# A change to a kernel

A Trainium2 kernel in Tile. Each change is traced through the code before it is run; then its result is given, and at the end why.

## The inputs

From the reference program:

~~~python
kernel_name = 'mk_adj_resnorm_d4_adj_512_239d31'
~~~

The reference program's inputs, by name, type and shape:

~~~text
x: float32 [3327, 512]
adj: int32 [3327, 3327]
L0_gnn_W: float32 [8, 512, 64]
L0_gnn_a1: float32 [8, 64]
L0_gnn_a2: float32 [8, 64]
L1_gnn_W_self: float32 [512, 512]
L1_gnn_b_self: float32 [512]
L1_gnn_W_nb: float32 [512, 512]
L1_gnn_b_nb: float32 [512]
L1_gnn_W_comb: float32 [1024, 512]
L1_gnn_b_comb: float32 [512]
L2_gnn_W_nb: float32 [512, 512]
L2_gnn_b_nb: float32 [512]
L2_gnn_W_line: float32 [512, 512]
L2_gnn_b_line: float32 [512]
L3_gnn_W: float32 [4, 128, 128]
L3_gnn_a: float32 [4, 256]
~~~

## The kernel

This version passes the check below. Parts that the changes do not touch are left out, as marked.

~~~python
from contextlib import ExitStack
import concourse.bass as bass
import concourse.tile as tile
from concourse import mybir
from concourse.masks import make_identity
from concourse._compat import with_exitstack
F32 = mybir.dt.float32
BF16 = mybir.dt.bfloat16
FP8 = mybir.dt.float8e4
F32R = mybir.dt.float32r
I32 = mybir.dt.int32
I8 = mybir.dt.int8
# ... lines 13 to 19 left out
DRAM = bass.MemoryType.DRAM
P = 128
# ... lines 22 to 48 left out
):
    nc = tc.nc
    N, D = x.shape
    NB = (N + P - 1) // P
    NP = NB * P
    LAST = N - (NB - 1) * P
    DC = D // P
    def row(src, n, rows=P):
        return bass.AP(tensor=src.tensor, offset=src.offset, ap=[[0, rows], [1, n]])
    const = ctx.enter_context(tc.tile_pool(name="const", bufs=1))
    dram = ctx.enter_context(tc.tile_pool(name="dram", bufs=1, space=DRAM))
# ... lines 60 to 120 left out
        for c0 in range(0, n, P):
# ... lines 122 to 127 left out
    def gat(lname, src, dst, H, OUT, load_weights, first):
        FUSED = OUT < P
        M = OUT + 1 if FUSED else OUT
        HM = H * M
        with ExitStack() as lay:
# ... lines 133 to 144 left out
            with tc.tile_pool(name=lname + "pw", bufs=1) as wp, \
                    tc.tile_pool(name=lname + "px", bufs=3) as xp, \
                    tc.tile_pool(name=lname + "pp", bufs=2, space=PSUM) as ps:
# ... lines 148 to 154 left out
                for b in range(NB):
# ... lines 156 to 160 left out
                    xt = xp.tile([P, DC, P], F32, name="xt")
# ... lines 162 to 166 left out
                    for c in range(DC):
                        nc.tensor.matmul(pf, xt[:, c, :], wa[:, c, :], start=c == 0, stop=c == DC - 1)
                    nc.vector.tensor_copy(f[:, :, b], pf)
                    if first:
                        wb = xp.tile([P, H, M], F32, name="wb")
                        nc.vector.tensor_copy(wb[:, :, :OUT], pw)
                        if FUSED:
                            nc.gpsimd.memset(wb[:, :, OUT:M], 1.0)
# ... lines 175 to 179 left out
            with ExitStack() as pa:
                one = pa.enter_context(tc.tile_pool(name=lname + "a1", bufs=1))
                two = pa.enter_context(tc.tile_pool(name=lname + "a2", bufs=2))
                ps = pa.enter_context(tc.tile_pool(name=lname + "ap", bufs=4, space=PSUM))
# ... lines 184 to 186 left out
                for b in range(NB):
                    ab = two.tile([P, NP], I32, name="ab")
                    load_adj(ab, b)
                    mneg = one.tile([P, NP], BF16, name="mneg", bufs=1 if first else 2)
                    if first:
# ... lines 192 to 202 left out
                        for q0 in range(0, NB, 8):
# ... lines 204 to 207 left out
                            nc.scalar.activation(ct[:, q0 * P:(q0 + n) * P],
                                                 pc[:, :n, :].rearrange("p q i -> p (q i)"),
                                                 AF.Identity, bias=minus1)
# ... lines 211 to 217 left out
            with tc.tile_pool(name=lname + "s", bufs=2) as sp, \
                    tc.tile_pool(name=lname + "sp", bufs=2, space=PSUM) as ps:
# ... lines 220 to 224 left out
                columns_to_rows(ps, sp, uv_d, uv.rearrange("p h s b -> p (h s b)"), H * 2 * NB)
                if first:
                    cols = sp.tile([P, 3, NB], F32, name="cols")
                    nc.vector.tensor_scalar(cols[:, 0, :], deg, 0.0, None, ALU.is_equal)
# ... lines 229 to 232 left out
                    columns_to_rows(ps, sp, rows_d, cols.rearrange("p s b -> p (s b)"), 3 * NB)
            with ExitStack() as pm:
                one = pm.enter_context(tc.tile_pool(name=lname + "m1", bufs=1))
                two = pm.enter_context(tc.tile_pool(name=lname + "m2", bufs=2))
                tp = pm.enter_context(tc.tile_pool(name=lname + "mt", bufs=4))
                fin = pm.enter_context(tc.tile_pool(name=lname + "mf", bufs=2))
# ... lines 239 to 244 left out
                with tc.tile_pool(name=lname + "cp", bufs=1, space=PSUM) as ps:
# ... lines 246 to 252 left out
                ps = pm.enter_context(tc.tile_pool(name=lname + "mp", bufs=2, space=PSUM))
                G = 512 // M
                for b0, nb in chunks(7):
                    W = nb * P
# ... lines 257 to 262 left out
                    for h in range(H):
# ... lines 264 to 268 left out
                        if not FUSED:
                            den = ps.tile([1, 2, 512], F32, name="den", bufs=1)
                        for j in range(NB):
                            t = tp.tile([P, 7 * P], F32, name="t")
                            tw = t[:, :W]
                            t3 = tw.rearrange("p (b i) -> p b i", i=P)
                            nc.scalar.activation(tw, ur[:, 1, :W], AF.Identity, bias=af2[:, h, j:j + 1])
                            nc.vector.scalar_tensor_tensor(tw, ur[:, 0, :W], f[:, H + h, j:j + 1], tw,
                                                           ALU.add, ALU.max)
                            nc.vector.scalar_tensor_tensor(t3, cc[:, :nb, j, :], BIG, t3, ALU.mult, ALU.min)
                            nc.scalar.activation(tw, tw, AF.Exp)
                            for s in range(2):
                                nc.tensor.matmul(acc[:M, s, :hw], wh[:, j, h * M:(h + 1) * M],
# ... lines 282 to 286 left out
                        for s in range(2):
                            nc.tensor.matmul(acc[:M, s, :hw], colsum[:, h * M:(h + 1) * M],
                                             empty[:, s * hw:(s + 1) * hw], start=False, stop=True)
                        ot = two.tile([P, 7 * P], F32, name="ot")
                        nc.scalar.copy(ot[:M, :W].rearrange("p (s i) -> p s i", s=2), acc[:M, :, :hw])
                        rden = two.tile([P, 7, 1], F32, name="rden")
                        if not FUSED:
# ... lines 294 to 297 left out
                            nc.scalar.copy(dr[:, :W].rearrange("p (s i) -> p s i", s=2), den[:, :, :hw])
# ... lines 299 to 302 left out
                        for q0 in range(0, nb, G):
                            n = min(G, nb - q0)
                            pt = ps.tile([P, G, M], F32, name="pt", tag="tr")
                            for q in range(n):
                                nc.tensor.transpose(pt[:, q, :], ot[:M, (q0 + q) * P:(q0 + q + 1) * P],
                                                    ident[:M, :M])
                            if FUSED:
                                nc.vector.reciprocal(rden[:, q0:q0 + n], pt[:, :n, OUT:M])
                            nc.vector.tensor_mul(hb[:, q0:q0 + n, h, :], pt[:, :n, :OUT],
                                                 rden[:, q0:q0 + n].to_broadcast([P, n, OUT]))
                    for q in range(nb):
# ... lines 314 to 322 left out
                        layernorm_store(fin, e, b0 + q, dst)
    def aggregate(lname, src, dst, edge, rrow, load_weights, dense):
        with ExitStack() as lay:
            one = lay.enter_context(tc.tile_pool(name=lname + "1", bufs=1))
            two = lay.enter_context(tc.tile_pool(name=lname + "2", bufs=2))
            three = lay.enter_context(tc.tile_pool(name=lname + "3", bufs=3))
            fin = lay.enter_context(tc.tile_pool(name=lname + "f", bufs=2))
            pa = lay.enter_context(tc.tile_pool(name=lname + "pa", bufs=1, space=PSUM))
            ps = lay.enter_context(tc.tile_pool(name=lname + "ps", bufs=2, space=PSUM))
# ... lines 332 to 335 left out
            for b0, nb in chunks(4):
                W = nb * P
# ... lines 338 to 349 left out
                at = two.tile([P, DC, 4 * P], F32, name="at")
                for c in range(DC):
                    nc.vector.tensor_mul(at[:, c, :W], acc[:, c, :W], rr[:, :W])
                xt = two.tile([P, DC, 4 * P], F32, name="xt")
                for c in range(DC):
# ... lines 355 to 357 left out
                    nc.scalar.copy(xt[:, c, :W], pt[:, :W])
                dense(one, fin, ps, weights, b0, nb, at, xt, xr, dst)
    def transposed_weight(one, two, ps, src, name):
        wt = one.tile([P, DC, D], F32, name=name)
        raw = two.tile([P, DC, D], F32, name="raw", bufs=1)
        nc.sync.dma_start(raw, src.rearrange("(c p) d -> p c d", p=P))
        for c in range(DC):
# ... lines 365 to 367 left out
            nc.scalar.copy(wt[:, c, :], pt)
        return wt
    def l0_weights(wp, xp):
        H, _, OUT = l0_w.shape
# ... lines 372 to 375 left out
        for s, src in enumerate((l0_a1, l0_a2)):
# ... lines 377 to 381 left out
    def l1_weights(one, two, ps):
        ws = one.tile([P, DC, D], F32, name="ws")
        nc.sync.dma_start(ws, l1_w_self.rearrange("(c p) o -> p c o", p=P))
        wn = one.tile([P, DC, D], F32, name="wn")
        nc.sync.dma_start(wn, l1_w_nb.rearrange("(c p) o -> p c o", p=P))
# ... lines 387 to 394 left out
        return ws, wn, wc, bc, bs
    def l1_dense(one, fin, ps, weights, b0, nb, at, xt, xr, dst):
        ws, wn, wc, bc, bs = weights
        W = nb * P
        comb = one.tile([P, 2 * DC, 4 * P], F32, name="comb")
        for s, (w, v) in enumerate(((ws, xt), (wn, at))):
            for o in range(DC):
# ... lines 402 to 405 left out
                nc.scalar.activation(comb[:, s * DC + o, :W], pt[:, :W], AF.Identity, bias=bs[:, s, o:o + 1])
        for q in range(nb):
# ... lines 408 to 414 left out
            layernorm_store(fin, y, b0 + q, dst)
# ... lines 416 to 418 left out
    def l2_weights(one, two, ps):
        wn = transposed_weight(one, two, ps, l2_w_nb, "wn")
# ... lines 421 to 425 left out
        return wn, wl, bn, bl
    def l2_dense(one, fin, ps, weights, b0, nb, at, xt, xr, dst):
        wn, wl, bn, bl = weights
        for q in range(nb):
            z = []
            for name, w, bias, v in (("xj", wn, bn, at), ("xi", wl, bl, xt)):
# ... lines 432 to 438 left out
                z.append(zz)
# ... lines 440 to 442 left out
            layernorm_store(fin, y, b0 + q, dst)
    aggregate("l2", xs_d[1], xs_d[2], l2_edge, 2, l2_weights, l2_dense)
    def l3_weights(wp, xp):
        H, K, OUT = l3_w.shape
# ... lines 447 to 457 left out
        for c in range(4):
            for s in range(4):
                part, at = table[c][s]
                nc.vector.tensor_copy(w[:, c, :, s * Q:(s + 1) * Q], part[:, :, at, :])
# ... lines 462 to 472 left out
GROUP = 4
SPAN = 10
LATE = 10
DENSE0 = 12
DENSE = 2
AHEAD = 2
# ... lines 479 to 485 stand in the diff
        self.cuts, self.room, self.K, self.rounds, self.at = cuts, room, K, rounds, at
        L = self.L = -(-room // P)
        self.idx = pool.tile([P, L], U32, name=f"idx{name}")
        self.dst = pool.tile([P, L], BF16, name=f"dst{name}")
        self.nmid = pool.tile([P, 1], F32, name=f"nmid{name}")
    def places(self, c):
        return min(P, self.room - c * P)
class Banks:
    def __init__(self, rest, **pools):
        self.rest, self.pools, self.shared = rest, pools, {}
    def tile(self, *args, **kw):
        tag = kw.pop("tag", kw["name"])
        tag = self.shared.get(tag, tag)
        return self.pools.get(tag, self.rest).tile(*args, tag=tag, **kw)
class Ring:
    def __init__(self, width, *tiles):
        self.parts = [t[:, :t.shape[1] // width * width].rearrange("p (n w) -> p n w", w=width) for t in tiles]
        self.part, self.at, self.live = 0, 0, []
    def ahead(self):
        return self.parts[self.part].shape[1] - self.at
    def take(self, g):
        if self.at + g > self.parts[self.part].shape[1]:
            self.part, self.at = (self.part + 1) % len(self.parts), 0
        part, at = self.part, self.at
        self.at += g
        assert all(part != q or at + g <= a or a + n <= at for q, a, n in self.live)
        self.live.append((part, at, g))
        return self.parts[part][:, at:at + g, :]
    def done(self):
        self.live.pop(0)
class Stages:
    def __init__(self):
        self.live = []
    def add(self, stages):
        self.live.append(stages)
    def step(self):
        for stages in list(self.live):
            if next(stages, self) is self:
# ... lines 524 to 529 left out
def sparse_path(ctx, tc, flag_i, x, adj, l0_w, l0_a1, l0_a2, l1_w_self, l1_b_self, l1_w_nb, l1_b_nb,
                l1_w_comb, l1_b_comb, l2_w_nb, l2_b_nb, l2_w_line, l2_b_line, l3_w, l3_a, out):
    nc = tc.nc
    N, D = x.shape
    NB = (N + P - 1) // P
    NP = NB * P
    LAST = N - (NB - 1) * P
    DC = D // P
    HW = NP // 2
    assert LAST == P - 1 and NB % 2 == 0
    def row(src, n, rows=P):
        return bass.AP(tensor=src.tensor, offset=src.offset, ap=[[0, rows], [1, n]])
    def pool_in(lay, name, bufs=1, **kw):
        return lay.enter_context(tc.tile_pool(name=name, bufs=bufs, reuse_waits="tile", **kw))
    const = pool_in(ctx, "s_const")
    dram = ctx.enter_context(tc.tile_pool(name="s_dram", bufs=1, space=DRAM))
    keep = pool_in(ctx, "s_keep")
    order = [*range(1, FIRST + 1), 0, *range(FIRST + 1, NB)]
    lists = []
    for b in range(NB):
        parts = HEAVY if b == 0 else ((0, SEGMENTS[b], CAPS[b], SLOTS[b], SEGMENTS[b], 1),)
        total = parts[-1][1]
        lists.append([])
        for q, (s0, s1, room, K, n, rounds) in enumerate(parts):
            cuts = [int(NP * ((s0 + (s1 - s0) * s / n) / total) ** 2) // 2 * 2 for s in range(n + 1)]
            cuts = [c for i, c in enumerate(cuts) if i in (0, n) or c >= 8 * rounds]
            lists[b].append(EdgeList(keep, f"{b}_{q}", cuts, room, K, rounds, sum(map(len, lists)) - 0))
    NL = sum(map(len, lists))
# ... lines 558 to 581 left out
    lane1 = iota("lane1", P, BF16, 1, 1, 0)
# ... lines 583 to 590 left out
    before = const.tile([P, P], BF16, name="before")
# ... lines 592 to 601 left out
        nc.gpsimd.memset(dl[:, 0, 0:1], 0.5)
        nc.gpsimd.memset(dl[0:1, 0, 0:1], 0.5 + P / 2)
        nc.gpsimd.memset(dl[:, 1, 0:1], 0.0)
    point5 = const.tile([P, 1], F32, name="point5")
    nc.gpsimd.memset(point5, 0.5)
    H0, _, OUT0 = l0_w.shape
# ... lines 608 to 616 stand in the diff
    def store(dst_d, b, t, shift=0):
        for p0, p1 in rows_of(b):
            nc.sync.dma_start(dst_d[shift + b * P + p0:shift + b * P + p1, :], t[p0:p1])
    def load(t, src_d, b):
        if b == NB - 1:
            nc.gpsimd.memset(t[96:P, :], 0.0)
        for p0, p1 in rows_of(b):
            nc.sync.dma_start(t[p0:p1], src_d[b * P + p0:b * P + p1, :])
    def transposed(pool, ps, src, xsum=None, b=0):
# ... lines 626 to 628 left out
        xt = pool.tile([P, DC, P], F32, name="xt")
        if xsum is None:
            nc.scalar.copy(xt, pt)
            return xt
        n = LAST if b == NB - 1 else P
        for c in range(DC):
            nc.scalar.activation(xt[:, c, :n], pt[:, c, :n], AF.Identity, accum_out=xsum[:, c, b:b + 1])
        if n < P:
            nc.scalar.copy(xt[:, :, n:], pt[:, :, n:])
        return xt
    def times(ps, xt, w):
        po = ps.tile([P, D], F32, name="po")
        for c in range(DC):
            nc.tensor.matmul(po, xt[:, c, :], w[:, c], start=c == 0, stop=c == DC - 1)
        return po
# ... lines 644 to 649 left out
    def rstd(fin, mv):
        for _ in range(AHEAD):
# ... lines 652 to 675 left out
    def pieces(t3, t, src=None):
        src = t if src is None else src
        nc.scalar.copy(t3[:, 0], src)
        yield
        nc.vector.tensor_sub(t, src, t3[:, 0])
        yield
        nc.scalar.copy(t3[:, 1], t)
        yield
        nc.vector.tensor_sub(t3[:, 2], t, t3[:, 1])
    def scaled(o, y, mv, rs):
        nc.vector.tensor_scalar(o, y, mv[:, 0:1], rs, ALU.subtract, ALU.mult)
    def scaled_by_act(o, y, fin, mv, rs):
        nm = fin.tile([P, 1], F32, name="nm")
        nc.vector.scalar_tensor_tensor(nm, mv[:, 0:1], -1.0, rs, ALU.mult, ALU.mult)
        nc.scalar.activation(o, y, AF.Identity, bias=nm, scale=rs)
    def structure(big, mid, ps, m0):
# ... lines 692 to 703 left out
        def masks(b, ab):
            ms = []
            for s in range(2):
                m = m0[:, s * HW:(s + 1) * HW] if b == 0 else big.tile([P, HW], BF16, name="m", bufs=2)
                nc.scalar.activation(m, ab[s], AF.Sign, accum_out=half[:, s, b:b + 1])
                ms.append(m)
# ... lines 710 to 712 left out
        for k, b in enumerate(order):
# ... lines 714 to 718 left out
            if many:
                nc.vector.tensor_add(deg[:, b:b + 1], half[:, 0, b:b + 1], half[:, 1, b:b + 1])
                lone = mid.tile([P, 1], F32, name="lone")
                nc.vector.tensor_scalar(lone, deg[:, b:b + 1], 0.0, None, ALU.is_equal)
            for q, l in enumerate(lists[b]):
# ... lines 724 to 730 left out
                for s in range(len(cuts) - 1):
# ... lines 732 to 737 left out
                    if s == (len(cuts) - 1) // 2:
                        if q == 0 and ab is not None:
# ... lines 740 to 753 left out
                elif q == 0:
# ... lines 755 to 764 left out
                nc.scalar.activation(here, p1[:, 0:1], AF.Identity, bias=point5, scale=-1.0)
                nc.scalar.copy(start, p1[:, 0:1])
                nc.scalar.copy(sl[:, 0:1], p1[:, 0:1])
                nc.scalar.activation(l.nmid, p1[:, 1:2], AF.Identity, bias=ones[:, 0:1])
# ... lines 769 to 772 left out
                nc.scalar.copy(dl[:, 0, 1:1 + K + 1], p2[:, :K + 1])
                nc.vector.tensor_sub(dl[:, 1, 1:1 + K + 1], p2[:, :K + 1], dl[:, 0, 1:1 + K + 1])
                W = K + 2
                G = min(SPAN, 512 // W)
                for c0 in range(0, L, G):
                    g = min(G, L - c0)
                    u = mid.tile([P, g * P], BF16, name="u")
                    nc.scalar.activation(u, place[:, c0 * P:(c0 + g) * P], AF.Sign, bias=here)
# ... lines 781 to 787 left out
                    nc.scalar.copy(vc[:, :g * W], pv[:, :g * W])
# ... lines 789 to 791 left out
                    nc.vector.tensor_sub(off[:, :, 0], pos[:, c0:c0 + g], v[:, :, 1])
                    eq = mid.tile([P, g, K], I16, name="eq")
                    nc.vector.tensor_tensor(eq, slot[:, None, :K].to_broadcast([P, g, K]),
                                            off.to_broadcast([P, g, K]), ALU.is_equal)
                    nc.vector.tensor_mul(eq, eq, v[:, :, 2:])
                    with nc.allow_low_precision(reason="whole numbers below 4096"):
                        nc.vector.tensor_reduce(l.idx[:, c0:c0 + g], eq, AX.X, ALU.add)
                    nc.vector.scalar_tensor_tensor(l.dst[:, c0:c0 + g], l.idx[:, c0:c0 + g], 0.0, v[:, :, 0],
                                                   ALU.is_gt, ALU.mult)
            yield k
    def groups(ring, blocks=range(NB)):
        for b in blocks:
            at = 0
            for l in lists[b]:
                c0 = 0
                while c0 < l.L:
                    left = l.L - c0
                    g = -(-left // -(-left // GROUP))
                    if 1 < ring.ahead() < g:
                        g = ring.ahead()
                    yield b, l, c0, g, at
                    c0 += g
                    at += g
    def gather(ring, table, l, c0, g):
        t = ring.take(g)
        for c in range(g):
            m = l.places(c0 + c)
            nc.gpsimd.indirect_dma_start(
                out=t[:m, c, :], out_offset=None, in_=table[:, :],
                in_offset=bass.IndirectOffsetOnAxis(ap=l.idx[:m, c0 + c:c0 + c + 1], axis=0))
        return t
    def kept(sall, b, at, g):
        return None if sall is None or b == 0 else sall[:, first[b] + at:first[b] + at + g, :]
    def select(pool, which, c0, g, dtype=F32, s=None):
        kw = {} if s is None else dict(saturate=False)
        s = pool.tile([P, GROUP, P], dtype, name="sel") if s is None else s
        nc.vector.tensor_tensor(s[:, :g, :], lane1[:, None, :].to_broadcast([P, g, P]),
                                which[:, c0:c0 + g, None].to_broadcast([P, g, P]), ALU.is_equal, **kw)
        return s
    class Gat:
        def __init__(self, name, table, H, OUT, w, k):
            self.table, self.H, self.OUT, self.w, self.k = table, H, OUT, w, k
            self.M = OUT + 2
# ... lines 835 to 838 left out
        def products(self, ps, xt):
            pw = []
            for s in range(2):
                pw.append(ps.tile([P, self.w.shape[3]], F32, name="po"))
                for c in range(DC):
                    nc.tensor.matmul(pw[s], xt[:, c, :], self.w[:, c, s, :], start=c == 0, stop=c == DC - 1)
            return pw
        def write(self, b, pool, pw):
            H, OUT = self.H, self.OUT
            hh = H // 2
            tb = pool.tile([P, H, self.M], F32, name="tg")
            for s in range(2):
                by_head = pw[s].rearrange("p (h m) -> p h m", h=hh)
                nc.scalar.copy(tb[:, s * hh:(s + 1) * hh, :], by_head[:, :, 1:])
                nc.scalar.copy(self.fall[:, :2 * H, b].rearrange("p (k t h) -> p k t h", k=2, t=2)[:, :, s, :],
                               by_head[:, :, 0:OUT + 2:OUT + 1].rearrange("p h k -> p k h"))
            store(self.table, b, tb.rearrange("p h m -> p (h m)"), 2)
        def finish(self, pool, ps):
            H, OUT = self.H, self.OUT
            mean = pool.tile([1, H, self.M], F32, name="mean")
# ... lines 859 to 889 left out
            if self.k:
                wide = self.factors(pool, bc, f2)
            sh = pool.tile([P, H, NB], F32, name="sh")
            nc.vector.tensor_tensor(sh, f1, bc[:, :H, None].to_broadcast([P, H, NB]), ALU.add)
# ... lines 894 to 898 left out
            for _ in pieces(self.own, self.fall[:, H:, :]):
                pass
            sp = pool.tile([P, H], F32, name="sp")
            nc.vector.tensor_add(sp, bc[:, :H], bc[:, H:2 * H])
            mxs = mx[:, 0:1]
            nc.vector.tensor_reduce(mxs, sp, AX.X, ALU.max)
            if self.k:
                nc.vector.tensor_tensor(mxs, mxs, wide, ALU.max)
            nc.vector.tensor_scalar(spread[:, self.k:self.k + 1], mxs, RANGE, None, ALU.is_gt)
        def factors(self, pool, bc, f2):
# ... lines 909 to 917 left out
            nc.vector.tensor_scalar(self.up, f2, most[:, 0:1], None, ALU.subtract)
            nc.vector.tensor_scalar(self.low, f2, GAT_ALPHA, most[:, 0:1], ALU.mult, ALU.subtract)
            for t in (self.up, self.low):
                nc.scalar.activation(t, t, AF.Exp)
            wide = pool.tile([P, 1], F32, name="wide")
# ... lines 923 to 929 stand in the diff
            for h in range(H):
                nc.vector.tensor_scalar(dg[:, h, :], ident, self.fall[:, h, 0:1], None, ALU.mult)
            pf = ps.tile([P, H * P], F32, name="pf", tag="pg")
            nc.tensor.matmul(pf, ones, dg.rearrange("p h i -> p (h i)"), start=True, stop=True)
            f1 = pool.tile([P, H, P], F32, name="f1b", bufs=1)
            nc.scalar.activation(f1, pf.rearrange("p (h i) -> p h i", i=P), AF.Exp, scale=1.0 - GAT_ALPHA)
            pl = ps.tile([P, H * P], F32, name="pl", tag="pg")
# ... lines 937 to 943 stand in the diff
            for s in range(2):
                nc.tensor.matmul(acc[s], lone, G[0:1, s * hh:(s + 1) * hh, :], start=True, stop=False)
# ... lines 946 to 952 stand in the diff
                    masks[0] = mp.tile([P, 4, P], F32, name="mk")
                    n = min(4, NB - c)
                    nc.scalar.activation(masks[0][:, :n, :], row0[:, c:c + n, :], AF.Identity)
                mask = masks[0]
                wt = pool.tile([P, H, P], F32, name="wt")
                for h in range(H):
                    nc.vector.tensor_scalar(wt[:m, h, :], f1[:m, h, :], self.up[:m, h, c:c + 1],
                                            self.low[:m, h, c:c + 1], ALU.mult, ALU.max)
                nc.vector.tensor_mul(wt[:m], wt[:m], mask[:m, c % 4, None, :].to_broadcast([m, H, P]))
                nc.scalar.copy(G[:m, :, OUT], ones[:m, :H])
                yield
                for h in range(H):
                    nc.tensor.matmul(acc[h // hh][:, h % hh, :OUT + 1], wt[:m, h, :], G[:m, h, :OUT + 1],
                                     start=False, stop=h % hh == hh - 1 and c == NB - 1)
                if c == NB - 1:
                    done(0, acc)
            for c in range(NB):
                yield unit(c)
        def group(self, item, pools, accs, done, sall=None):
            b, l, c0, g, at = item
            ring, sp, pacc, pone = pools
            H, OUT, M = self.H, self.OUT, self.M
            hh = H // 2
            G = gather(ring, self.table, l, c0, g)
            m = l.places(c0 + g - 1)
            for p0 in range(m, P, 32):
                nc.scalar.copy(G[p0:p0 + 32, g - 1].rearrange("p (h m) -> p h m", m=M)[:, :, OUT:],
                               zeros[p0:p0 + 32, :2 * H].rearrange("p (h s) -> p h s", s=2))
            far = sp.tile([P, GROUP * P], I16, name="far")
            nc.scalar.activation(far[:, :g * P], place[:, c0 * P:(c0 + g) * P], AF.Abs, bias=l.nmid, scale=2.0)
            yield
            have = kept(sall, b, at, g)
            ds = sp.tile([P, GROUP * P], BF16, name="ds")
# ... lines 986 to 988 left out
            pe = pg[:, :GROUP * 2 * H].rearrange("p (c s h) -> p c s h", c=GROUP, s=2)
            w = pg[:, GROUP * 2 * H:GROUP * 3 * H].rearrange("p (c h) -> p c h", c=GROUP)
# ... lines 991 to 994 left out
            S = sp.tile([P, GROUP, P], F32, name="sel")
            if have is None:
# ... lines 997 to 1000 left out
            sc = sp.tile([P, GROUP, 2, H], F32, name="sc")
            Gh = G.rearrange("p c (h m) -> p c h m", m=M)
# ... lines 1003 to 1006 left out
            if have is None:
                nc.scalar.copy(S[:, :g], turned[:, :g * P].rearrange("p (c i) -> p c i", i=P))
            else:
                nc.scalar.activation(S[:, :g], have, AF.Identity)
            yield
            Gc = G.rearrange("p c (h m) -> p (c h) m", m=M)
            nc.vector.tensor_mul(Gc[:, :, :OUT], Gc[:, :, :OUT],
                                 w[:, :g].rearrange("p c (h o) -> p (c h) o", o=1).to_broadcast([P, g * H, OUT]))
            yield
            if at == 0:
                accs[b] = [pacc.tile([P, hh, M], F32, name="acc") for s in range(2)]
            for c in range(g):
                m = l.places(c0 + c)
                for s in range(2):
                    nc.tensor.matmul(accs[b][s], S[:m, c, :], G[:m, c, s * hh * M:(s + 1) * hh * M],
                                     start=at + c == 0, stop=at + c == chunks_of[b] - 1)
            ring.done()
            if at + g == chunks_of[b]:
                done(b, accs.pop(b))
        def summed(self, fin, acc, xb):
            H, OUT = self.H, self.OUT
# ... lines 1028 to 1033 left out
            for s in range(2):
                for k in range(hh):
                    nc.scalar.activation(h[:, s, k], acc[s][:, k, :OUT], AF.Identity, scale=rden[:, s, k])
# ... lines 1037 to 1043 left out
            rs = yield from (rstd if self.k == 0 else power)(fin, mv)
# ... lines 1045 to 1053 left out
                score = w[:, c].rearrange("p s (h m) -> p s h m", h=hh)
                nc.vector.tensor_reduce(score[:, :, :, k * (OUT + 1)], pr, AX.X, ALU.add)
            nc.vector.tensor_scalar(score[:, :, :, OUT + 2], score[:, :, :, OUT + 1], GAT_ALPHA, None, ALU.mult)
    wpool = pool_in(ctx, "s_w")
    bias1 = wpool.tile([P, D], F32, name="bias1")
    row0 = wpool.tile([P, NB, P], FP8, name="row0")
# ... lines 1060 to 1066 stand in the diff
        at, free = free, free + n * mybir.dt.size(dtype) // 4
        return rows[:, at:free].bitcast(dtype)
    free = 0
    code = iota("code", NP, U16, 1, 2, 0, big)
    mid = pool_in(listlay, "l0mid")
    wx = pool_in(wxlay, "l1wx", side="right").tile([P, DC, D], F32, name="wx")
    wn = pool_in(lay, "l1wn", side="right").tile([P, DC, D], F32, name="wn1")
    work = Stages()
    with ExitStack() as pro:
        wp = pool_in(pro, "l0pw", side="right")
        xp = pool_in(pro, "l0px", 2, side="right")
        ps3 = pool_in(pro, "l0pp3", 3, space=PSUM)
        ps2 = pool_in(pro, "l0pp2", 2, space=PSUM)
        ps1 = pool_in(pro, "l0pp1", 1, space=PSUM)
        ps = Banks(ps1, po=ps3, tr=ps2)
        banks = Banks(ps1, pv=ps2)
        m0 = lent(NP, BF16)
        made = structure(big, mid, banks, m0)
        w0 = lent(DC * (D + 3 * H0)).rearrange("p (c s o) -> p c s o", c=DC, s=2)
# ... lines 1086 to 1089 left out
        a0 = lent(2 * D).rearrange("p (s h o) -> p s h o", s=2, h=H0)
        for s, src in enumerate((l0_a1, l0_a2)):
# ... lines 1092 to 1095 left out
        def projection(b):
            load(xres[b], x, b)
            yield
            xt = transposed(xp, ps, xres[b], g0.xsum, b)
            yield
            pw = g0.products(ps, xt)
            yield
            g0.write(b, xp, pw)
        def fused_weights():
            wc = lent(2 * DC * D).rearrange("p (c o) -> p c o", o=D)
# ... lines 1106 to 1112 left out
            for s, (src, o) in enumerate(((l1_w_self, wx), (l1_w_nb, wn))):
                for i in range(DC):
# ... lines 1115 to 1119 left out
                    po = times(ps, rt, wc[:, s * DC:(s + 1) * DC, :])
                    nc.scalar.copy(o[:, i, :], po)
            pb = ps.tile([P, D], F32, name="po")
            for k in range(2 * DC):
                bb = wp.tile([P, P], F32, name="bb", bufs=2)
                nc.vector.tensor_copy(bb, bs[:, k].to_broadcast([P, P]))
# ... lines 1126 to 1134 stand in the diff
            so_far = lent(NP, I16)
            nc.gpsimd.memset(rows[:, free:], 0.0)
            near = so_far.bitcast(BF16)
            nc.vector.tensor_tensor_scan(so_far, m0, m0, 0.0, ALU.add, ALU.bypass)
            for o in (row0, near0):
                if o is near0:
                    nc.vector.scalar_tensor_tensor(near, so_far, KEEP, m0, ALU.is_le, ALU.mult)
                for c0 in range(0, NB, 8):
                    g = min(8, NB - c0)
                    yield
                    pt = banks.tile([P, 8, P], BF16, name="lp")
                    for c in range(g):
                        src = m0 if o is row0 else near
                        nc.tensor.transpose(pt[:, c, :], src[:, (c0 + c) * P:(c0 + c + 1) * P], ident16)
                    nc.scalar.activation(o[:, c0:c0 + g, :], pt[:, :g, :], AF.Identity, saturate=False)
        ready, whole = -1, True
        def more(n=1):
            nonlocal ready, whole
            for k in range(n):
                b = next(made, None)
                whole = b is not None or ready == NB - 1
                ready = ready if b is None else b
# ... lines 1157 to 1171 left out
    pools = (Ring(H0 * (OUT0 + 2), rows), pool_in(lay, "l0s", 2, side="right"),
             pool_in(lay, "l0pa", 4, space=PSUM), pool_in(lay, "l0p2", 2, space=PSUM))
    fin = pool_in(lay, "l0f", side="right")
    ps = pool_in(lay, "l0p1", 1, space=PSUM)
    banks.rest, banks.pools, banks.shared = ps, {}, dict(lp="tr", pv="po")
    accs, xin = {}, {}
    def layer0(b, acc):
        work.add(layer0_end(b, acc))
    def layer0_end(b, acc):
        yield
        x1 = xres[b]
        e, mv, rs = yield from g0.summed(fin, acc, x1)
        scaled_by_act(x1, e, fin, mv, rs)
# ... lines 1185 to 1194 stand in the diff
        zb = fin.tile([P, D], F32, name="tb", bufs=2)
        nc.scalar.copy(zb, times(ps, xt, wx))
        store(z1_d, b, zb)
    wn2 = None
    def transposed_weights():
        for src, o in ((l2_w_nb, wn2), (l2_w_line, wl2)):
            for k in range(DC):
# ... lines 1202 to 1208 left out
                nc.scalar.copy(o[:, :, k * P:(k + 1) * P], pt)
    w2lay = ExitStack()
    for k, item in enumerate(groups(pools[0], order)):
        while ready < order.index(item[0]):
            more()
        work.add(g0.group(item, pools, accs, layer0))
        work.step()
# ... lines 1216 to 1223 stand in the diff
            rawp = pool_in(lay, "l2raw", 2)
            work.add(transposed_weights())
    work.drain()
    lay.close()
    ctx.enter_context(tc.manual_schedule())
# ... lines 1229 to 1233 left out
    def first_items():
        for c0 in range(0, NB, GROUP):
            yield 0, None, c0, min(GROUP, NB - c0), c0
    def mixed():
        left, ahead = list(range(1, NB)), 0
        mean = sum(chunks_of[1:]) / len(left)
        while left:
            b = left.pop(0 if ahead >= 0 else -1)
            ahead += mean - chunks_of[b]
            yield b
    def mean_group(item, table, whole0, done, sall=None):
        b, l, c0, g, at = item
        n = NB if b == 0 else chunks_of[b]
        if b == 0:
            G = ring.take(g)
            for c in range(g):
# ... lines 1250 to 1269 stand in the diff
    ends = Stages()
# ... lines 1271 to 1277 stand in the diff
    with ExitStack() as lay:
        fin = pool_in(lay, "l1f", 2)
        wp = pool_in(lay, "l2b")
        bn = wp.tile([P, D], F32, name="bn")
        nc.sync.dma_start(bn, row(l2_b_nb, D))
        bl = wp.tile([P, D], F32, name="bl")
        nc.sync.dma_start(bl, row(l2_b_line, D))
        ps = pool_in(lay, "l1ps", 2, space=PSUM)
        xts = pool_in(lay, "l1xt", 4)
        early, late, stored = list(range(NB - LATE0, NB)), [], set()
        def self_part(b):
            yield
            xt = transposed(xts, ps, xres[b])
            yield
            zb = fin.tile([P, D], F32, name="tb")
            nc.scalar.copy(zb, times(ps, xt, wx))
            store(z1_d, b, zb)
        def layer1_end(b, acc):
            yield
            zb = xin.pop(b)
# ... lines 1298 to 1302 left out
            rs = yield from root(fin, mv)
            x2 = xres[b]
            scaled(x2, y, mv, rs)
            yield
            xt = transposed(xts, ps, x2)
            yield
            po = times(ps, xt, wn2)
# ... lines 1310 to 1322 stand in the diff
            if xt is None:
                xt = transposed(xts, ps, xres[b])
                yield
            po = times(ps, xt, wl2)
            yield
            xi = fin.tile([P, D], F32, name="xi")
# ... lines 1329 to 1331 left out
        for items in (first_items(), groups(ring, range(1, NB))):
            for item in items:
                b, at = item[0], item[4]
                if at == 0:
                    assert b not in early
                    xin[b] = fin.tile([P, D], F32, name="zb", bufs=3)
                    load(xin[b], z1_d, b)
                work.add(mean_group(item, t1_d, row0, lambda b, acc: ends.add(layer1_end(b, acc))))
                if early:
                    ends.add(self_part(early.pop(0)))
                both()
        items = list(first_items())
        while items or late or work.live or ends.live:
            if items and all(k in stored for k in range(items[0][2], items[0][2] + items[0][3])):
                work.add(mean_group(items.pop(0), t2_d, near0, lambda b, acc: summed2.append((b, acc))))
            if late and len(items) < 7:
                ends.add(own_part(late.pop(0)))
# ... lines 1349 to 1351 left out
    sall = pool_in(ctx, "s_all").tile([P, first[NB], P], FP8, name="sall")
    with ExitStack() as lay:
        fin = pool_in(lay, "l2f", 2)
        ps4 = pool_in(lay, "l2p4", 4, space=PSUM)
        ps = Banks(pool_in(lay, "l2p2", 2, space=PSUM), po=ps4)
        wp = pool_in(lay, "l3w")
        w3 = wp.tile([P, DC, 2, (D + 3 * H3) // 2], F32, name="w3")
        g3 = Gat("g3", t3_d, H3, OUT3, w3, 1)
        def score_parts():
            Q = OUT3 // 4
            raw3 = wp.tile([P, H3, 4, Q], F32, name="raw3")
            nc.sync.dma_start(raw3.rearrange("p h s q -> p h (s q)"), l3_w.rearrange("h p o -> p h o"))
            a3 = wp.tile([P, 2, H3, OUT3], F32, name="a3")
            for s in range(2):
                nc.sync.dma_start(a3[:, s], bass.AP(tensor=l3_a.tensor, offset=l3_a.offset + s * OUT3,
                                                    ap=[[0, P], [2 * OUT3, H3], [1, OUT3]]))
            yield
            yield
            for c, parts in enumerate(((0, 1, 2, 3), (-1, 0, 3, -2), (-2, -3, 0, 1), (-3, 2, -1, 0))):
                yield
                for s, part in enumerate(parts):
                    o = by_heads(w3, c, H3)[:, :, :, s * Q:(s + 1) * Q]
                    src = raw3[:, :, abs(part), :].rearrange("p (s h) q -> p s h q", s=2)
                    if part < 0:
# ... lines 1376 to 1379 left out
            score_weights(w3, wp, a3, H3, OUT3)
        weights = score_parts()
        ends.add(weights)
        def layer2_end(b, acc):
# ... lines 1384 to 1390 left out
            rs = yield from root(fin, mv)
            scaled(xres[b], y, mv, rs)
            yield
            xt = transposed(fin, ps, xres[b], g3.xsum, b)
            yield
            pw = g3.products(ps, xt)
            yield
            g3.write(b, fin, pw)
        for item in groups(ring, mixed()):
            work.add(mean_group(item, t2_d, near0, lambda b, acc: ends.add(layer2_end(b, acc)), sall))
            both()
            if summed2 and weights not in ends.live:
                ends.add(layer2_end(*summed2.pop()))
        while work.live or ends.live:
            both()
        assert not summed2
# ... lines 1407 to 1413 stand in the diff
            ends.add(layer3_end(b, acc))
        def layer3_end(b, acc):
            yield
            e, mv, rs = yield from g3.summed(fin, acc, xres[b])
            o = fin.tile([P, D], F32, name="o")
            scaled_by_act(o, e, fin, mv, rs)
            store(out, b, o)
        def verdict():
# ... lines 1422 to 1430 left out
            room = fin.tile([P, NL], F32, name="room")
            for ls in lists:
                for l in ls:
                    nc.gpsimd.memset(room[:, l.at:l.at + 1], float(l.room))
            yield
            nc.vector.tensor_tensor(bad[:, 1, :], bad[:, 1, :], room, ALU.is_gt)
# ... lines 1437 to 1439 left out
            nc.vector.tensor_add(tot[:, 0:1], tot[:, 0:1], tot[:, 1:2])
            yield
            pt = pools[3].tile([P, 512], F32, name="pg")
            nc.tensor.matmul(pt[0:1, 0:1], tot[:, 0:1], ones[:, 0:1], start=True, stop=True)
            nc.vector.tensor_copy(flag_i, pt[0:1, 0:1])
        nc.scalar.preload_act_table_set("natural_log_exp_and_others")
# ... lines 1446 to 1452 stand in the diff
                unit = next(units, None)
                if unit is not None:
                    dense.add(unit)
                dense.step()
        ends.add(verdict())
        steps(DENSE0)
        for item in groups(pools[0], range(1, NB)):
            work.add(g3.group(item, pools, accs, layer3, sall))
# ... lines 1461 to 1465 left out
def kernel_body(ctx: ExitStack, tc: tile.TileContext, *args):
    nc = tc.nc
    pool = ctx.enter_context(tc.tile_pool(name="flagp", bufs=1))
# ... lines 1469 to 1477 left out
def kernel(**inputs):
# ... lines 1479 to 1481 left out
    from concourse import mybir as _mybir
    from concourse.bass_utils import run_bass_kernel_spmd as _run
    nc = _bacc.Bacc("TRN2", target_bir_lowering=False, num_devices=1)
    arrays, args = {}, []
    for name in _INS:
        a = _np.ascontiguousarray(inputs[name])
        arrays[f"in_{name}_dram"] = a
        args.append(nc.dram_tensor(f"in_{name}_dram", a.shape, _mybir.dt.from_np(a.dtype), kind="ExternalInput").ap())
    for i, (shape, dtype) in enumerate(_OUTS):
        dt = _mybir.dt.from_np(_np.dtype(dtype))
        args.append(nc.dram_tensor(f"out_{i}_dram", shape, dt, kind="ExternalOutput").ap())
# ... lines 1493 to 1497 left out
~~~

## The check

Each version is built for the chip and then run in the instruction-level simulator with its race detector on. The run must end, and the outputs must be finite and agree with the reference within bounds. A version can fail by a data race, a semaphore race, a deadlock, NaN or inf, wrong values, a read of memory that it has not written, or a refusal by the build. The simulator fills memory that was never written with NaN and refuses most reads of bytes that still belong to an earlier tile. Tile gives a tile its slot at its first write; tiles of one tag take their slots in the order in which the code first writes them, while other ready work may be reordered; a deadlock over slots is found when the kernel is built. The race detector takes semaphore waits and drains, with what follows from them, as order. Queue order serves between TensorE's matmuls and transposes, except in the row-tile case below; on another engine it does not order a compute instruction's write after an earlier compute instruction's read, whatever the distance. It also counts as data races, when nothing orders them, two engines on one PSUM bank and 32-partition quadrant, reads included; two matmuls from different row tiles of one tiling mode into one bank and quadrant; and two Pool instructions in which different Q7 cores both read or both write the same 16 partitions, the cores being counted from each operand's start partition. A wait on an engine's compute instruction covers its earlier compute instructions. Most reads of SBUF or PSUM bytes last written under another tensor's name are refused, padding included.

## Change 1, to the kernel above

~~~diff
--- before.py
+++ after.py
@@ -479,7 +479,7 @@
 LATE0 = 16
 FIRST = 3
 RING = 22 * 528
-MORE = 3072
+MEAN = 17
 RANGE = 60.0
 class EdgeList:
     def __init__(self, pool, name, cuts, room, K, rounds, at):
@@ -608,9 +608,9 @@
     H3, _, OUT3 = l3_w.shape
     ROWS = N + 2
     t0_d = dram.tile([ROWS, H0 * (OUT0 + 2)], F32, name="t0_d")
-    t1_d = dram.tile([ROWS, 3 * D], BF16, name="t1_d")
+    t1_d = dram.tile([ROWS, D], F32, name="t1_d")
     z1_d = dram.tile([NP, D], F32, name="z1_d")
-    t2_d = dram.tile([ROWS, 3 * D], BF16, name="t2_d")
+    t2_d = dram.tile([ROWS, D], F32, name="t2_d")
     t3_d = dram.tile([ROWS, H3 * (OUT3 + 2)], F32, name="t3_d")
     def rows_of(b):
         return [(0, P)] if b < NB - 1 else [(0, 112), (112, LAST)]
@@ -923,7 +923,7 @@
             nc.vector.scalar_tensor_tensor(wide, most[:, 2:3], GAT_ALPHA, most[:, 0:1], ALU.mult, ALU.add)
             nc.vector.scalar_tensor_tensor(wide, most[:, 3:4], 1.0 - GAT_ALPHA, wide, ALU.mult, ALU.add)
             return wide
-        def first_block(self, pool, ps, pacc, mp, none, done):
+        def first_block(self, pool, ps, pacc, mp, none, done, room):
             H, OUT, M = self.H, self.OUT, self.M
             hh = H // 2
             dg = pool.tile([P, H, P], F32, name="wt")
@@ -937,7 +937,9 @@
             nc.tensor.matmul(pl[0:1, :P], none, ident, start=True, stop=True)
             lone = pool.tile([P, H, P], F32, name="wt")[0:1, 0, :]
             nc.scalar.copy(lone, pl[0:1, :P])
-            G = pool.tile([P, H, M], F32, name="gd", bufs=4)
+            held = [t.rearrange("p (h m) -> p h m", m=M) for t in
+                    (room[:, q * H * M:(q + 1) * H * M] for q in range(GROUP))]
+            G = held[-1]
             nc.sync.dma_start(G[0:1].rearrange("p h m -> p (h m)"), self.table[0:1, :])
             nc.scalar.copy(G[0:1, :, OUT], ones[0:1, :H])
             acc = [pacc.tile([P, hh, M], F32, name="acc") for s in range(2)]
@@ -946,7 +948,7 @@
             masks = [None]
             def unit(c):
                 m = LAST if c == NB - 1 else P
-                G = pool.tile([P, H, M], F32, name="gd", bufs=4)
+                G = held[c % GROUP]
                 nc.sync.dma_start(G[:m].rearrange("p h m -> p (h m)"), self.table[2 + c * P:2 + c * P + m, :])
                 yield
                 if c % 4 == 0:
@@ -1060,7 +1062,8 @@
     near0 = wpool.tile([P, NB, P], FP8, name="near0")
     xres = [wpool.tile([P, D], F32, name=f"xres{b}") for b in range(NB)]
     lay, listlay, wxlay = ExitStack(), ExitStack(), ExitStack()
-    rows = pool_in(ctx, "s_rows").tile([P, RING], F32, name="gt")
+    room = pool_in(ctx, "s_rows")
+    rows = room.tile([P, RING], F32, name="gt", tag="ring")
     big = pool_in(listlay, "l0big")
     def lent(n, dtype=F32):
         nonlocal free
@@ -1126,9 +1129,9 @@
                 nc.tensor.matmul(pb, bb, wc[:, k, :], start=k == 0, stop=k == 2 * DC - 1)
             nc.vector.tensor_add(bias1, pb, bc)
         def first_rows():
-            zeros16 = lent(3 * D, BF16)
-            nc.gpsimd.memset(zeros16, 0.0)
-            zero = zeros16[0:1, :]
+            blank = lent(D)
+            nc.gpsimd.memset(blank, 0.0)
+            zero = blank[0:1, :]
             for r in range(2):
                 nc.sync.dma_start(t1_d[r:r + 1, :], zero)
                 nc.sync.dma_start(t2_d[r:r + 1, :], zero)
@@ -1185,10 +1188,8 @@
         xt = transposed(fin, ps, x1)
         yield
         tb = fin.tile([P, D], F32, name="tb", bufs=2)
-        t3 = fin.tile([P, 3, D], BF16, name="t3", bufs=2)
-        for _ in pieces(t3, tb, times(ps, xt, wn)):
-            pass
-        store(t1_d, b, t3.rearrange("p s d -> p (s d)"), 2)
+        nc.scalar.copy(tb, times(ps, xt, wn))
+        store(t1_d, b, tb, 2)
         if b >= NB - LATE0:
             return
         yield
@@ -1216,8 +1217,10 @@
         more(2 if k % 8 == 0 else 1)
         if ready == NB - 1 and wn2 is None:
             listlay.close()
-            extra = pool_in(ctx, "s_more").tile([P, MORE], F32, name="gx")
-            sp = pool_in(ctx, "s_sel", 3)
+            aside = pool_in(ctx, "s_more", 2)
+            for _ in range(2):
+                aside.tile([P, GROUP * H3 * (OUT3 + 2)], F32, name="gx", tag="aside")
+            sp = pool_in(ctx, "s_sel", 2)
             wp = pool_in(w2lay, "l2w")
             wn2 = wp.tile([P, DC, D], F32, name="wn2")
             wl2 = wp.tile([P, DC, D], F32, name="wl2")
@@ -1250,20 +1253,32 @@
                 m = LAST if c0 + c == NB - 1 else P
                 r0 = 2 + (c0 + c) * P
                 nc.gpsimd.dma_start(G[:m, c, :], table[r0:r0 + m, :])
-            S = whole0[:, c0:c0 + g, :]
-            yield
         else:
             G = gather(ring, table, l, c0, g)
-            yield
-            S = select(sp, l.dst, c0, g, BF16, kept(sall, b, at, g))
+        yield
+        S, hi = sels.pop(0), upper.pop(0)
+        sels.append(S)
+        upper.append(hi)
+        if b == 0:
+            nc.scalar.activation(S[:, :g], whole0[:, c0:c0 + g, :], AF.Identity)
+        elif sall is None:
+            nc.vector.tensor_tensor(S[:, :g], lane1[:, None, :].to_broadcast([P, g, P]),
+                                    l.dst[:, c0:c0 + g, None].to_broadcast([P, g, P]), ALU.is_equal)
+        else:
+            have = select(sp, l.dst, c0, g, BF16, kept(sall, b, at, g))
+            nc.scalar.activation(S[:, :g], have, AF.Identity)
+        nc.scalar.copy(hi[:, :g], G)
+        yield
+        lo = G.bitcast(F32R)
+        nc.vector.tensor_sub(lo, G, hi[:, :g].bitcast(F32))
         yield
         if at == 0:
             accs[b] = pacc.tile([P, D], F32, name="acc")
         for c in range(g):
-            m = LAST if b == 0 and c0 + c == NB - 1 else P if b == 0 or sall else l.places(c0 + c)
-            for k in range(3):
-                nc.tensor.matmul(accs[b], S[:m, c, :], G[:m, c, k * D:(k + 1) * D],
-                                 start=at + c + k == 0, stop=k == 2 and at + c == n - 1)
+            m = l.places(c0 + c) if b else LAST if c0 + c == NB - 1 else P
+            for k, part in enumerate((hi, lo)):
+                nc.tensor.matmul(accs[b], S[:m, c, :], part[:m, c, :],
+                                 start=at + c + k == 0, stop=k == 1 and at + c == n - 1)
         ring.done()
         if at + g == n:
             done(b, accs.pop(b))
@@ -1271,7 +1286,14 @@
     def both():
         work.step()
         ends.step()
-    ring = Ring(3 * D, rows.bitcast(BF16), extra.bitcast(BF16))
+    gm = room.tile([P, RING], F32R, name="gm", tag="ring")
+    wide, narrow = GROUP * D, GROUP * P
+    ring = Ring(D, gm[:, :MEAN * D].bitcast(F32))
+    upper = [gm[:, MEAN * D:MEAN * D + wide]]
+    upper += [aside.tile([P, GROUP * H3 * (OUT3 + 2)], F32R, name="hi", tag="aside")[:, :wide] for _ in range(2)]
+    upper = [t.rearrange("p (c d) -> p c d", d=D) for t in upper]
+    sels = [gm[:, MEAN * D + wide:MEAN * D + wide + narrow].rearrange("p (c i) -> p c i", i=P)]
+    sels += [sp.tile([P, GROUP, P], F32R, name="selr") for _ in range(2)]
     mlay = ExitStack()
     pacc = pool_in(mlay, "l1pa", 2, space=PSUM)
     summed2 = []
@@ -1310,13 +1332,11 @@
             yield
             tb = fin.tile([P, D], F32, name="tb")
             nc.vector.tensor_add(tb, po, bn)
-            t3 = fin.tile([P, 3, D], BF16, name="t3")
             if b < NB - LATE:
                 ends.add(own_part(b, xt))
             else:
                 late.append(b)
-            yield from pieces(t3, tb)
-            store(t2_d, b, t3.rearrange("p s d -> p (s d)"), 2)
+            store(t2_d, b, tb, 2)
             stored.add(b)
         def own_part(b, xt=None):
             yield
@@ -1407,7 +1427,9 @@
         g3.finish(fin, ps)
     mlay.close()
     with ExitStack() as lay:
-        pools = (Ring(H3 * (OUT3 + 2), rows, extra), pool_in(lay, "l3s", 3),
+        rows = room.tile([P, RING], F32, name="gr", tag="ring")
+        extra = [aside.tile([P, GROUP * H3 * (OUT3 + 2)], F32, name=name, tag="aside") for name in ("gx", "gd")]
+        pools = (Ring(H3 * (OUT3 + 2), rows, extra[0]), pool_in(lay, "l3s", 3),
                  pool_in(lay, "l3pa", 4, space=PSUM), pool_in(lay, "l3p1", 3, space=PSUM))
         fin = pool_in(lay, "l3f", 2)
         def layer3(b, acc):
@@ -1446,7 +1468,7 @@
         nl = fin.tile([P, 1], F32, name="nl")
         nc.vector.tensor_scalar(nl, deg[:, 0:1], 0.0, None, ALU.is_equal)
         units = g3.first_block(pool_in(lay, "l3d", 2), pools[3], pools[2], pool_in(lay, "l3pm", 1, space=PSUM),
-                               nl, layer3)
+                               nl, layer3, extra[1])
         dense = Stages()
         def steps(n):
             for _ in range(n):
~~~

### Trace

1. Hunks in order.
 - Constants: `MORE` goes, `MEAN = 17` comes.
 - `t1_d`, `t2_d`: DRAM rows become `[ROWS, D]` F32 instead of `3 * D` BF16.
 - `first_block`: takes `room`; `G` comes from four views `held` of it instead of tag `gd`.
 - `rows`: now tag `ring` in the kept pool `room`, one buffer.
 - `first_rows`: `blank = lent(D)` in place of 3D BF16.
 - `layer0_end`: one F32 `tb` stored, no `t3`.
 - After `listlay.close()`: pool `aside` with two buffers; `sp` goes from 3 to 2.
 - `mean_group`: F32R `S`, `hi`, in-place `lo`, two matmuls per chunk.
 - Before layer 1: tile `gm` (F32R, tag `ring`), lists `upper` and `sels`, a 17-slot ring.
 - `layer1_end`: F32 `tb` stored.
 - Layer 3: new tiles `gr` (tag `ring`) and `gx`, `gd` (tag `aside`); the call passes `extra[1]`.

2. Sizes. `GROUP * H3 * (OUT3 + 2)` has to hold `wide = GROUP * D`, and `RING = 22 * 528`. D = 512 with H3 * (OUT3 + 2) = 520 fits the code: `aside` tiles are 2080 words and `wide` is 2048. In `gm` the use is 17*512 + 2048 + 512 = 11264 words of 11616. In bounds on these widths.

3. Does `blank` still serve? `lent(D)` gives 512 F32 words, the Pool memset covers all of them, and `zero = blank[0:1, :]` matches one table row `[1, D]` F32. `nc.gpsimd.memset(rows[:, free:], 0.0)` still clears everything from the new `free` on. Closed. It also shows that the tile `gt` was made fully defined before layer 0 gathered into it.

4. DRAM tables. `store(t1_d, b, tb, 2)` writes `[P, D]` F32 rows, and the gathers read `table[:, :]` into `t[:m, c, :]`, whose last dimension is D because `Ring(D, gm[:, :MEAN * D].bitcast(F32))`. Both sides are F32, so there is no DMA cast. The Trainium skill (DMA: Bandwidth & Descriptors) says a float32r destination always casts; the F32 view avoids that. Legal.

5. `mean_group` stages. Stage 1 gathers, 2 writes `S` and `hi`, 3 subtracts in place, 4 multiplies. Group k takes a buffer in step t+1 and finishes in t+3; group k+3 takes the same one in t+4. Three entries in `sels` and `upper` suffice. Ring: in step t+3 the older group runs first and calls `ring.done()`, then the new one takes; at most two groups (8 slots) remain live, plus 4 new and at most 3 wasted by the wrap, 15 of 17. The assertion in `take` holds.

6. Matmul operands. `S`, `hi` and `lo` are all F32R and written as F32R by ScalarE or VectorE; the output is `[P, D]` F32, one bank at D = 512. `start=at + c + k == 0` is true once and `stop` at k = 1 of the last chunk. The split keeps G as hi + lo, so no large rounding loss is visible. Closed.

7. New read in stage 2: `nc.scalar.copy(hi[:, :g], G)` reads all 128 partitions, while `gather` writes only `t[:m, c, :]` with `m = l.places(c0 + c)`. Who writes the rows m to 127 under the name `gm`? For block 0 the chunks come in fours: slots 0-3, 4-7, 8-11, 12-15, then 16+4 > 17 wraps to 0. Were there at least 16 full chunks (`LATE0 = 16` and `early` start above 0 make NB larger than 16), slots 0 to 15 are filled in all rows. The 127-row last chunk then lands on a slot already full. Slot 16 is not touched by block 0 on groups of four; its first writer is some later list's chunk. If that chunk is a partial one, the copy reads unwritten rows. `CAPS` is left out, so this remains possible, not certain. The matmul itself stays within `[:m]`.

8. The `aside` tag. The first two tiles are never written and take no slot. The two `hi` tiles take the two slots, then `gx` and `gd` follow when those are finished. No third live tile; no cycle. `ring` likewise goes `gt`, `gm`, `gr` in code order, each after the former's last use. The same holds for `sp`: two `selr` tiles held.

9. `first_block` with `extra[1]`: `G[0:1]` of `held[3]` is written by DMA before the `lone` matmuls read row 0. `unit(3)` rewrites it later, which Tile orders. In `unit`, the reads are `G[:m, h, :OUT + 1]` and `G[:m, :, OUT]`, within the rows just loaded. Closed.

10. Layer 3 ring: `rows = room.tile([P, RING], F32, name="gr", tag="ring")`. Formerly the ring was over `gt`, cleared and filled long before, and over `gx`, which block 0's mean chunks had filled. Now both are fresh names. Who writes them before the first read? Only `gather`, on `[:m]`, and in `Gat.group` the loop `for p0 in range(m, P, 32)`, which copies `zeros` into columns `OUT:` of each head only, in chunk g-1.

11. Next the reads in the same group. `nc.vector.tensor_mul(Gc[:, :, :OUT], Gc[:, :, :OUT], ...)` takes all 128 partitions and columns `0:OUT` of every chunk of the group. Rows m to 127 of columns `0:OUT` in the last chunk are written by nothing named `gr`. Under `gt` these bytes held earlier finite values, and that was enough, since the later matmul reads only `S[:m]` and `G[:m]`.

12. Can a full chunk have filled those rows first? The ring starts at slot 0 of 22 with `groups(pools[0], range(1, NB))`, block 1 first. For a list of L chunks the last chunk sits at slot L-1 on the first trip, never used before. The second list's chunks follow, and so on until the 22 slots are used. Unless every early room is a multiple of 128, the first partial list in this trip reads unwritten rows. `places` returns `min(P, self.room - c * P)`, and the zeroing loop steps 32 rows, so partial rooms are what the code provides for. The `CAPS` values themselves are left out.

13. Might an unseen line clear `gr`? The layer 3 opening, from `rows = room.tile` through `pools`, `fin`, `layer3`, `layer3_end`, is printed with no memset; the `room` memsets in `verdict` touch `fin`'s tile of the same name, not this one. The first-block units use `extra[1]`. So the bytes of rows m to 127 were last written as `gm`, and the check refuses such a read.

14. Space: `aside` and `selr` grow the total while the `t3` tiles and the four `gd` buffers leave; the total cannot be formed.

15. Weighing. Operand types, ring arithmetic and accumulation flags close. Two reads of all partitions over partially gathered slots stay open: the `hi` copy at slot 16 of `gm` (possible, earlier), and the layer 3 `tensor_mul` over fresh `gr` (near certain with any partial room among the first lists). Both give the same kind of failure: bytes of another tile read under a new name. The forecast is a refused read.

Verdict before the run: it reads memory that it has not written, or goes out of bounds (chance of passing: 9 in 100).

### Result

The version read memory that it had not written, or went out of bounds.

~~~text
RuntimeError: Attempt to read data for sbuf tensor gr_13521 (id: 1675) accessed memory that's potentially conflicting with
  - gm_8153 (line 1289, id: 1182)
~~~

## Trying a fix

Steps 10 to 13 found it: gr_13521 (id 1675) is layer 3's `gr`, gm_8153 (line 1289, id 1182) the mean ring whose bytes it inherits. `extra[0]`, `gx`, is a fresh name too. Clearing both before the first gather defines every row under the new names.

~~~diff
--- before.py
+++ after.py
@@ -1430,4 +1430,6 @@
         rows = room.tile([P, RING], F32, name="gr", tag="ring")
         extra = [aside.tile([P, GROUP * H3 * (OUT3 + 2)], F32, name=name, tag="aside") for name in ("gx", "gd")]
+        for t in (rows, extra[0]):
+            nc.gpsimd.memset(t, 0.0)
         pools = (Ring(H3 * (OUT3 + 2), rows, extra[0]), pool_in(lay, "l3s", 3),
                  pool_in(lay, "l3pa", 4, space=PSUM), pool_in(lay, "l3p1", 3, space=PSUM))
~~~

Both layer 3 ring tiles are written whole before any gather, so `tensor_mul` meets zeros or gathered rows. All mean groups are drained earlier in the code, so the memsets wait only on work already issued, and space is unchanged. `gd` is read only where loaded. What remains is a fault in layer 3 that the refusal hid, or a value outside the bounds; neither looks likely. Chance of passing: 85 in 100.

The patched version passed the check.

The pass confirms that the clears define the padding that layer 3 reads; they cure the refused read, with no run on a chip. The clear of `gx` was not tested alone. The message names two tiles and no instruction; that `tensor_mul` makes the read follows from the printed lines, with lines 1003 to 1006 of the same function left out. On a later trip of the ring the padding can also hold products that `tensor_mul` left in place, not only zeros or gathered rows; these too were written under the tile's own name. The patch gives up the chance to gather into either tile before its clear has ended. Widening the zero loop in `Gat.group` to columns `:OUT` would be another way, not run, given a zero source wide enough.

## Why change 1 failed

The rule comes from the check: for most reads, bytes must be written under the name they are read by, padding included. Before the change, the ring kept the name `gt` and `gx` was already filled, so the padding read met bytes of its own tile. On a chip, not run, the padding products would stay in their own lanes, as the Trainium skill says of VectorE, and the matmul takes only `S[:m, c, :]` and `G[:m, c, ...]`. So by the printed lines the clears change no output value; they give the unused padding a write under its own tile, which the check demands.

The trace in hindsight. The forecast was right. Steps 11 and 12 decided it, and step 13 named the earlier owner of the bytes correctly.

Step 9 is wrong in one detail, which does not touch the forecast: in `unit`, `G[:m, :, OUT]` is the output of `nc.scalar.copy`, so it is a write and not a read. The sum for `gm` in step 2 and that of step 5 hold.

The doubt in step 7 about slot 16 was not met: the patched version leaves `MEAN = 17` and the `hi` copy as they were, and it passed. Steps 7 and 12 rested on the left-out `CAPS`. In step 3, "fully defined" for `gt` rested partly on left-out writers, as the memset starts at `free`.

To carry over. When storage that persisted under one tile name is given a fresh tile, check that every byte read has by then been written under the new name, padding included. Here a full-partition read followed a gather that fills only the first m rows of a slot.
